# A change to a kernel

A Trainium2 kernel in Tile for eight cores. Each change is traced through the code before it is run; then its result is given, and at the end why.

## The inputs

From the reference program:

~~~python
kernel_name = 'mk_vit_tower_d1_tok_img1024_r4_cdf952'
~~~

The reference program's inputs, by name, type and shape, before any split over the cores:

~~~text
x: bfloat16 [16, 3, 256, 256]
L0_tok_scharr: bfloat16 [2, 1, 3, 3]
L0_attn_W_dq: bfloat16 [256, 64]
L0_attn_W_uq: bfloat16 [64, 256]
L0_attn_W_dkv: bfloat16 [256, 64]
L0_attn_W_uk: bfloat16 [64, 256]
L0_attn_W_uv: bfloat16 [64, 256]
L0_attn_W_o: bfloat16 [256, 256]
L0_ffn_weight: bfloat16 [256, 256]
~~~

## The kernel

This version passes the check below.

~~~python
import concourse.bass as bass
import concourse.tile as tile
from concourse import mybir
from concourse.libnrt import PhysicalAddress
from concourse.replica_groups import get_dma_mask_from_physical, logical_to_physical_core_id
F32 = mybir.dt.float32
F16 = mybir.dt.float16
BF16 = mybir.dt.bfloat16
ALU = mybir.AluOpType
ACT = mybir.ActivationFunctionType
AX = mybir.AxisListType.X
GRAY = (0.2989, 0.587, 0.114)
EPS = 1e-5
def input_shard_spec():
    return {"x": (("core_a", "core_b", "hbm"), None, None, None)}
def kernel(tc, ins, outs):
    nc = tc.nc
    x = ins["x"]
    out = outs[0]
    scharr = ins["L0_tok_scharr"]
    with (
        tc.sbuf_pool(name="const", bufs=1) as cp,
        tc.sbuf_pool(name="work", bufs=2) as wp,
        tc.sbuf_pool(name="pt", bufs=4) as ptp,
        tc.psum_pool(name="ps1", bufs=2) as ps1,
        tc.psum_pool(name="ps2", bufs=3) as ps2,
        tc.psum_pool(name="psm", bufs=1) as psm,
    ):
        with tc.manual_schedule():
            kb = cp.tile([128, 18], BF16, name="kb")
            nc.sync.dma_start(
                out=kb[:],
                in_=scharr[:, :, :, :].rearrange("e o y x -> (o e y x)").unsqueeze(0).broadcast_to([128, 18]),
            )
            X = cp.tile([128, 2, 2, 3, 256], BF16, name="X")
            Wd = cp.tile([128, 2, 2, 64], BF16, name="Wd")
            WU = cp.tile([128, 512], BF16, name="WU")
            Wo = cp.tile([128, 2, 256], BF16, name="Wo")
            Wf = cp.tile([128, 2, 256], BF16, name="Wf")
            def load_x(b):
                for r in range(2):
                    nc.sync.dma_start(
                        out=X[:, b, r],
                        in_=x[b, :, r * 128 : (r + 1) * 128, :].rearrange("c p w -> p c w"),
                    )
            load_x(0)
            nc.sync.dma_start(out=Wd[:, :, 0], in_=ins["L0_attn_W_dq"][:, :].rearrange("(t p) d -> p t d", p=128))
            nc.sync.dma_start(out=Wd[:, :, 1], in_=ins["L0_attn_W_dkv"][:, :].rearrange("(t p) d -> p t d", p=128))
            nc.sync.dma_start(out=WU[0:64, 0:256], in_=ins["L0_attn_W_uq"][:, :])
            nc.sync.dma_start(out=WU[64:128, 0:256], in_=ins["L0_attn_W_uk"][:, :])
            nc.sync.dma_start(out=WU[64:128, 256:512], in_=ins["L0_attn_W_uv"][:, :])
            load_x(1)
            nc.sync.dma_start(out=Wf[:], in_=ins["L0_ffn_weight"][:, :].rearrange("(t p) d -> p t d", p=128))
            nc.sync.dma_start(out=Wo[:], in_=ins["L0_attn_W_o"][:, :].rearrange("(t p) d -> p t d", p=128))
            pid = nc.sync.partition_id()
            warm = cp.tile([128, 1], F32, name="warm")
            nc.vector.memset(warm[:], 1.0)
            nc.scalar.activation(out=warm[:], in_=warm[:], func=ACT.Exp)
            zt = cp.tile([128, 512], BF16, name="zt")
            nc.gpsimd.memset(zt[:].bitcast(F32), 0.0)
            idf = cp.tile([128, 128], F32, name="idf")
            nc.gpsimd.memset(idf[:], 1.0)
            nc.gpsimd.affine_select(
                out=idf[:], in_=idf[:], pattern=[[1, 128]], compare_op=ALU.is_equal, fill=0.0,
                base=0, channel_multiplier=-1,
            )
            band = cp.tile([128, 3, 132], F16, name="band")
            nc.gpsimd.memset(band[:], 1.0)
            for dy in range(3):
                nc.gpsimd.affine_select(
                    out=band[:, dy], in_=band[:, dy], pattern=[[1, 132]], compare_op=ALU.is_equal,
                    fill=0.0, base=-3 + dy, channel_multiplier=-1,
                )
            G = cp.tile([128, 2, 2, 258], F16, name="G")
            nc.gpsimd.memset(G[:, :, :, 0:1], 0.0)
            nc.gpsimd.memset(G[:, :, :, 257:258], 0.0)
            T = cp.tile([128, 6, 386], F16, name="T")
            nc.vector.memset(T[:], 0.0)
            idb = cp.tile([128, 128], BF16, name="idb")
            idh = cp.tile([128, 128], F16, name="idh")
            nc.vector.tensor_copy(out=idb[:], in_=idf[:])
            nc.vector.tensor_copy(out=idh[:], in_=idf[:])
            pm = cp.tile([128, 2], F32, name="pm")
            cst = cp.tile([128, 2], F32, name="cst")
            for par in range(2):
                nc.vector.reduce_sum(
                    out=pm[:, par : par + 1], in_=idf[:].rearrange("p (j a c) -> p j a c", a=2, c=16)[:, :, par, :],
                    axis=mybir.AxisListType.XY,
                )
                nc.vector.reduce_sum(
                    out=cst[:, par : par + 1], in_=idf[:].rearrange("p (j c) -> p j c", c=32)[:, :, 16 - 16 * par], axis=AX
                )
            sel = cp.tile([128, 2, 128], F16, name="sel")
            ones = cp.tile([128, 256], F16, name="ones")
            crow = cp.tile([128, 2, 128], F16, name="crow")
            kbf = cp.tile([128, 2, 3, 3], F32, name="kbf")
            nc.vector.tensor_scalar(
                out=kbf[:].rearrange("p e y x -> p (e y x)"), in0=kb[:], scalar1=0.5, scalar2=None, op0=ALU.mult
            )
            P0 = cp.tile([128, 6, 132], F16, name="P0")
            P1 = cp.tile([128, 6, 132], F16, name="P1")
            P2 = cp.tile([128, 6, 132], F16, name="P2")
            def tap(dy, i, P, eng):
                k = kbf[:, i // 3, dy, i % 3 : i % 3 + 1]
                if eng is nc.scalar:
                    eng.activation(out=P[:, i], in_=band[:, dy], func=ACT.Copy, scale=k)
                else:
                    eng.tensor_scalar(out=P[:, i], in0=band[:, dy], scalar1=k, scalar2=None, op0=ALU.mult)
            def join_taps(e, last):
                i = slice(3 * e, 3 * e + 3)
                if last:
                    nc.vector.tensor_tensor(out=T[:, i, 128:260], in0=P0[:, i], in1=P1[:, i], op=ALU.add)
                else:
                    nc.vector.tensor_tensor(out=P1[:, i], in0=P1[:, i], in1=P2[:, i], op=ALU.add)
            t0 = [wp.tile([128, 2, 256], F32, name="t0") for b in range(2)]
            t1 = [wp.tile([128, 2, 256], F32, name="t1") for b in range(2)]
            def gray0(b, r):
                nc.scalar.mul(out=t0[b][:, r], in_=X[:, b, r, 0], mul=GRAY[0])
            def gray1(b, r):
                nc.vector.scalar_tensor_tensor(
                    out=t1[b][:, r], in0=X[:, b, r, 1], scalar=GRAY[1], in1=t0[b][:, r], op0=ALU.mult, op1=ALU.add
                )
            def gray2(b, r):
                nc.vector.scalar_tensor_tensor(
                    out=G[:, b, r, 1:257], in0=X[:, b, r, 2], scalar=GRAY[2], in1=t1[b][:, r], op0=ALU.mult,
                    op1=ALU.add,
                )
            def conv(b, gap=None):
                E = ps1.tile([128, 2, 512], F32, name="E", tag="s1")
                for e in range(2):
                    for r in range(2):
                        for dx in range(3):
                            nc.tensor.matmul(
                                E[:, r, e * 256 : e * 256 + 256], lhsT=T[:, e * 3 + dx, 130:258],
                                rhs=G[:, b, r, dx : dx + 256], start=(e == 0 and dx == 0), stop=False,
                                skip_group_check=True,
                            )
                if gap is not None:
                    gap()
                for e in range(2):
                    for dx in range(3):
                        last = e == 1 and dx == 2
                        nc.tensor.matmul(
                            E[:, 0, e * 256 : e * 256 + 256], lhsT=T[0:32, e * 3 + dx, 2:130],
                            rhs=G[0:32, b, 1, dx : dx + 256], start=False, stop=last, skip_group_check=True,
                        )
                        nc.tensor.matmul(
                            E[:, 1, e * 256 : e * 256 + 256], lhsT=T[96:128, e * 3 + dx, 258:386],
                            rhs=G[96:128, b, 0, dx : dx + 256], start=False, stop=last, skip_group_check=True,
                            tile_position=(96, 0),
                        )
                return E
            h = [cp.tile([128, 2, 256], F16, name=f"h{b}") for b in range(2)]
            hT = [None, None]
            QT, KT = [None] * 2, [None] * 2
            eps = cp.tile([128, 1], F32, name="eps")
            nc.vector.memset(eps[:], EPS)
            nhalf = cp.tile([128, 2], F32, name="nhalf")
            nc.vector.memset(nhalf[:], -0.5)
            def rstd(mv, tag):
                ve = wp.tile([128, 2], F32, name=f"ve{tag}")
                rs = wp.tile([128, 2], F32, name=f"rs{tag}")
                nc.vector.tensor_scalar(out=ve[:], in0=mv[:, :, 1], scalar1=EPS, scalar2=None, op0=ALU.add)
                nc.gpsimd.tensor_tensor(out=rs[:], in0=ve[:], in1=nhalf[:], op=ALU.pow)
                return rs
            def absolute(b, E, am, r):
                nc.scalar.activation(out=am[0][:, r], in_=E[:, r], func=ACT.Abs)
            def edge_tiles():
                return (
                    wp.tile([128, 2, 512], F16, name="a"), wp.tile([128, 2, 6], F32, name="st"),
                    wp.tile([128, 2, 2], F32, name="mv"),
                )
            def edge(b, am, r):
                nc.vector.tensor_tensor(out=h[b][:, r], in0=am[0][:, r, 0:256], in1=am[0][:, r, 256:512], op=ALU.add)
            def stat(src, am, r):
                nc.vector.bn_stats(out=am[1][:, r], in_=src[:, r])
            def aggr(am):
                for r in range(2):
                    nc.vector.bn_aggr(out=am[2][:, r], in_=am[1][:, r])
            def norm(b, am, rs):
                mv = am[2]
                hn = wp.tile([128, 2, 256], F16, name="hn")
                for r in range(2):
                    nc.vector.tensor_scalar(
                        out=hn[:, r], in0=h[b][:, r], scalar1=mv[:, r, 0:1], scalar2=rs[:, r : r + 1],
                        op0=ALU.subtract, op1=ALU.mult,
                    )
                return hn
            def transpose_h(b, hn):
                QT[b] = wp.tile([128, 2, 256], F16, name="QT")
                KT[b] = wp.tile([128, 2, 2, 256], F16, name="KT")
                hT[b] = wp.tile([128, 2, 2, 128], F16, name="hT")
                if b == 0:
                    tpt = []
                    for r in range(2):
                        tps = ps2.tile([128, 2, 128], F16, name="tps", tag="s2")
                        for t in range(2):
                            nc.tensor.transpose(tps[:, t], hn[:, r, t * 128 : (t + 1) * 128], idh[:])
                        tpt.append(tps)
                    nc.scalar.copy(out=hT[b][:, :, 0], in_=tpt[0][:])
                    nc.vector.tensor_copy(out=hT[b][:, :, 1], in_=tpt[1][:])
                else:
                    tps = ps2.tile([128, 2, 2, 128], F16, name="tps", tag="s2")
                    for r in range(2):
                        for t in range(2):
                            nc.tensor.transpose(tps[:, t, r], hn[:, r, t * 128 : (t + 1) * 128], idh[:])
                    nc.scalar.copy(out=hT[b][:], in_=tps[:])
            qkt = {}
            def project_q(b, gs, pool, tag):
                bank = pool.tile([128, 2, 256], F32, name=f"q{tag}", tag=tag)
                for g in gs:
                    qkt[b, g, 0] = bank
                    for t in range(2):
                        nc.tensor.matmul(
                            bank[:, g], lhsT=WQ[:, t, g * 128 : g * 128 + 128],
                            rhs=hT[b][:, t].rearrange("p r c -> p (r c)"), start=(t == 0), stop=(t == 1),
                        )
            def project_k(b, g, pool, tag, pars=(0, 1)):
                bank = pool.tile([128, 2, 256], F32, name=f"k{tag}", tag=tag)
                for i, par in enumerate(pars):
                    qkt[b, g, 1, par] = bank
                    o = bank[:, par]
                    nc.tensor.matmul(
                        o, lhsT=crow[:, par], rhs=ones[:], start=(i == 0), stop=False, skip_group_check=True
                    )
                    for t in range(2):
                        nc.tensor.matmul(
                            o, lhsT=WK[:, t, par, g * 128 : g * 128 + 128],
                            rhs=hT[b][:, t].rearrange("p r c -> p (r c)"), start=False, stop=(t == 1),
                            skip_group_check=True,
                        )
            def take_q(b, gs, eng=None):
                i = slice(gs[0], gs[-1] + 1)
                if eng is nc.vector:
                    eng.tensor_copy(out=QT[b][:, i], in_=qkt[b, gs[0], 0][:, i])
                else:
                    nc.scalar.copy(out=QT[b][:, i], in_=qkt[b, gs[0], 0][:, i])
            def take_k(b, g, pars=(0, 1), eng=None):
                i = slice(pars[0], pars[-1] + 1)
                if eng is nc.vector:
                    eng.tensor_copy(out=KT[b][:, g, i], in_=qkt[b, g, 1, pars[0]][:, i])
                else:
                    nc.scalar.copy(out=KT[b][:, g, i], in_=qkt[b, g, 1, pars[0]][:, i])
            def project_v(b):
                vps = ps2.tile([128, 2, 256], F32, name="vps", tag="s2")
                for r in range(2):
                    for t in range(2):
                        nc.tensor.matmul(
                            vps[:, r], lhsT=hT[b][:, t, r], rhs=WV[:, t], start=(t == 0), stop=(t == 1)
                        )
                qkt[b] = vps
            def take_v(b):
                nc.scalar.copy(out=VA[b][:, :, :, 0:16], in_=qkt[b][:].rearrange("p r (h d) -> p r h d", d=16))
            quad = lambda n: (n // 4, (n // 2) % 2, n % 2)
            s1t, s2t, mxt, r2t, ptt, ont = {}, {}, {}, {}, {}, {}
            Osb = [wp.tile([128, 2, 256], F16, name="Osb") for b in range(2)]
            def row_mm(o, lhsT, rhs, j, start, stop):
                nc.tensor.matmul(
                    o, lhsT=lhsT, rhs=rhs, start=start, stop=stop, skip_group_check=True, tile_position=(32 * j, 0)
                )
            diag = lambda ap: ap.rearrange("p (a c) -> p a c", c=128)[:, 0:3:2]
            def p1(n, half):
                b, g, par = quad(n)
                s1t[n, half] = ps1.tile([128, 2, 512], F32, name="s1", tag="s1")
                heads = [(2 * half + i, s1t[n, half][:, i, 0:384]) for i in range(2)]
                for j, o in heads:
                    rows = slice(32 * j, 32 * j + 32)
                    row_mm(diag(o), MQ[rows, 0], MK[rows], j, True, False)
                for j, o in heads:
                    rows = slice(32 * j, 32 * j + 32)
                    row_mm(o[:, 0:128], QT[b][rows, g, 0:128], KT[b][rows, g, par, 0:128], j, False, False)
                for j, o in heads:
                    rows = slice(32 * j, 32 * j + 32)
                    row_mm(o[:, 128:384], QT[b][rows, g, 128:256], KT[b][rows, g, par], j, False, True)
            def p2(n, half, wide=False):
                b, g, par = quad(n)
                if half == 0:
                    ptt[n] = ptp.tile([128, 4, 384], F16, name="PT")
                if wide:
                    s2w = ps1.tile([128, 2, 512], F32, name="s1", tag="s1")
                    heads = [(2 * half + i, s2w[:, i, 0:384]) for i in range(2)]
                else:
                    heads = [
                        (2 * half + i, ps2.tile([128, 512], F32, name="s2", tag="s2")[:, 0:384]) for i in range(2)
                    ]
                for j, o in heads:
                    rows = slice(32 * j, 32 * j + 32)
                    row_mm(diag(o), MK[rows, 0], MQ[rows], j, True, False)
                    row_mm(o[:, 0:256], KT[b][rows, g, par, 0:128], r2t[n][rows], j, False, False)
                    row_mm(o[:, 256:384], KT[b][rows, g, par, 128:256], r2t[n][rows, 128:256], j, False, True)
                s2t[n, half] = s2w[:, :, 0:384] if wide else heads
            def exps(n, half):
                if isinstance(s2t[n, half], list):
                    for j, o in s2t[n, half]:
                        nc.scalar.activation(out=ptt[n][:, j], in_=o, func=ACT.Exp, scale=64.0)
                else:
                    nc.scalar.activation(
                        out=ptt[n][:, 2 * half : 2 * half + 2], in_=s2t[n, half], func=ACT.Exp, scale=64.0
                    )
            def reduce(n, half):
                if half == 0:
                    mxt[n] = wp.tile([128, 4, 3], F32, name="mx")
                nc.vector.tensor_reduce(
                    out=mxt[n][:, 2 * half : 2 * half + 2],
                    in_=s1t[n, half][:, :, 0:384].rearrange("p s (a c) -> p s a c", c=128), axis=AX, op=ALU.max,
                    negate=True,
                )
            def negmax(n):
                c = 16 - 16 * (n % 2)
                nm = NM[n % 4]
                mx = mxt[n]
                nc.vector.tensor_copy(out=nm[:, 0, :, c], in_=mx[:, :, 0])
                nc.vector.tensor_tensor(out=nm[:, 1, :, c], in0=mx[:, :, 1], in1=mx[:, :, 2], op=ALU.min)
            def nt(n, mnt=None):
                b, g, par = quad(n)
                mnt = mb[:, 256:512] if mnt is None else mnt
                nc.tensor.matmul(
                    mnt, lhsT=sel[:, par], rhs=QT[b][:, g], start=True, stop=False, skip_group_check=True
                )
                for q in range(2):
                    nc.tensor.matmul(
                        mnt[:, q * 128 : q * 128 + 128], lhsT=NM[n % 4][:, q].rearrange("p a c -> p (a c)"),
                        rhs=idh[:], start=False, stop=True, skip_group_check=True,
                    )
                r2t[n] = wp.tile([128, 256], F16, name="R2")
                nc.scalar.copy(out=r2t[n][:], in_=mnt)
            def hold():
                for i in range(3):
                    nc.tensor.matmul(
                        mb[:, 0:120], lhsT=zt[:, 0:128], rhs=zt[:, 0:120], start=True, stop=True,
                        skip_group_check=True,
                    )
            mvt = {}
            def av(n, dummies=True, tile=None):
                b, g, par = quad(n)
                PT = ptt[n]
                mv = mb if tile is None else tile
                if len(mv.shape) == 3:
                    mvt[n] = mv[:, :, 384:452].rearrange("p q (j d) -> p q j d", j=4)
                else:
                    mvt[n] = mv[:, 0:136].rearrange("p (q j d) -> p q j d", q=2, j=4)
                if dummies:
                    hold()
                for j in range(4):
                    hg = g * 8 + 2 * j + par
                    nc.tensor.matmul(
                        mvt[n][:, 0, j], lhsT=PT[:, j, 0:128], rhs=VA[b][:, 0, hg], start=True, stop=True,
                        skip_group_check=True,
                    )
                    nc.tensor.matmul(
                        mvt[n][:, 1, j], lhsT=PT[:, j, 128:256], rhs=VA[b][:, 0, hg], start=True, stop=False,
                        skip_group_check=True,
                    )
                    nc.tensor.matmul(
                        mvt[n][:, 1, j], lhsT=PT[:, j, 256:384], rhs=VA[b][:, 1, hg], start=False,
                        stop=True, skip_group_check=True,
                    )
            rct = {}
            def recip(n):
                rct[n] = wp.tile([128, 2, 4], F32, name="rc")
                nc.vector.reciprocal(out=rct[n][:], in_=mvt[n][:, :, :, 16])
            def post(n):
                b, g, par = quad(n)
                if par == 0:
                    ont[n // 2] = wp.tile([128, 2, 4, 2, 16], F16, name="On")
                nc.vector.tensor_tensor(
                    out=ont[n // 2][:, :, :, par], in0=mvt[n][:, :, :, 0:16],
                    in1=rct[n][:].unsqueeze(3).broadcast_to([128, 2, 4, 16]), op=ALU.mult,
                )
            def otrans(u, eng=None, ops=None):
                b, g = u // 2, u % 2
                if ops is None:
                    ops = ps2.tile([128, 2, 128], F16, name="ops", tag="s2")[:]
                for q in range(2):
                    nc.tensor.transpose(ops[:, q], ont[u][:, q].rearrange("p j a c -> p (j a c)"), idh[:])
                copy = nc.scalar.copy if eng is None else eng.tensor_copy
                copy(out=Osb[b][:, g], in_=ops.rearrange("p a c -> p (a c)"))
            Ys = [None, None]
            ppt = {}
            def wo(b, g):
                if g == 0:
                    ppt[b] = ps2.tile([128, 2, 256], F32, name="pp", tag="s2")
                for q in range(2):
                    nc.tensor.matmul(
                        ppt[b][:, q], lhsT=Osb[b][:, g, q * 128 : q * 128 + 128], rhs=Woh[:, g],
                        start=(g == 0 and q == 0), stop=(g == 1), skip_group_check=True,
                    )
            bk = [{}, {}]
            def back_tiles(b):
                v = bk[b]
                v["h2"] = wp.tile([128, 2, 256], F16, name="h2")
                v["st"] = wp.tile([128, 2, 6], F32, name="stb")
                v["mv"] = wp.tile([128, 2, 2], F32, name="mvb")
                v["rs"] = wp.tile([128, 2], F32, name="rsb")
                v["nT"] = wp.tile([128, 2, 2, 128], F16, name="nT")
                Ys[b] = [wp.tile([128, 256], BF16, name=f"Y{q}") for q in range(2)]
            def back_psum(b):
                if b == 0:
                    bk[b]["tp"] = ps2.tile([128, 2, 2, 128], F16, name="tp0", tag="s2")
                else:
                    bk[b]["pp"] = [ps2.tile([128, 256], F32, name="pp1", tag="s2") for q in range(2)]
            def transpose_wo(tr):
                wt = tr[:, 0:256].bitcast(F16).rearrange("p (t c) -> p t c", t=2)
                for t in range(2):
                    for g in range(2):
                        nc.tensor.transpose(
                            wt[:, t, g * 128 : g * 128 + 128], Woh[:, g, t * 128 : t * 128 + 128], idh[:]
                        )
                return wt
            def compose_wo():
                ws = ps1.tile([128, 2, 512], F32, name="ws", tag="s1")[:, 0].rearrange("p (g c) -> p g c", g=2)
                for g in range(2):
                    for t in range(2):
                        nc.tensor.matmul(
                            ws[:, g], lhsT=WoT[:, t, g * 128 : g * 128 + 128], rhs=ST[:, t],
                            start=(g == 0 and t == 0), stop=(t == 1), skip_group_check=True,
                        )
                return ws
            def transpose_raw(tr):
                hp = tr[:, 256:512].bitcast(F16).rearrange("p (t r c) -> p t r c", t=2, r=2)
                for r in range(2):
                    for t in range(2):
                        nc.tensor.transpose(hp[:, t, r], h[1][:, r, t * 128 : (t + 1) * 128], idh[:])
                return hp
            def ffn_tile(b):
                bk[b]["fp"] = ps1.tile([128, 2, 512], F32, name="fp", tag="s1")[:, 0].rearrange("p (q c) -> p q c", q=2)
            def ffn_part(lhs, rhs, first, last):
                for q in range(2):
                    for t in range(2) if rhs is ST else (last,):
                        nc.tensor.matmul(
                            bk[1]["fp"][:, q], lhsT=lhs[:, t, q * 128 : q * 128 + 128], rhs=rhs[:, t],
                            start=(first and q == 0 and t == 0), stop=(last == 1), skip_group_check=True,
                        )
            def residual():
                for q in range(2):
                    nc.tensor.matmul(
                        bk[1]["pp"][q][:], lhsT=idh[:], rhs=h[1][:, q], start=True, stop=False, skip_group_check=True
                    )
            def wo1(g):
                for q in range(2):
                    nc.tensor.matmul(
                        bk[1]["pp"][q][:], lhsT=Osb[1][:, g, q * 128 : q * 128 + 128], rhs=Woh[:, g], start=False,
                        stop=(g == 1), skip_group_check=True,
                    )
            def back_h2(b, q):
                nc.vector.tensor_tensor(out=bk[b]["h2"][:, q], in0=ppt[b][:, q], in1=h[b][:, q], op=ALU.add)
            def back_t(b, q):
                for t in range(2):
                    nc.tensor.transpose(
                        bk[b]["tp"][:, q, t], bk[b]["h2"][:, q, t * 128 : (t + 1) * 128], idh[:]
                    )
            def back_nt(b, q, copy):
                copy(out=bk[b]["nT"][:, q], in_=bk[b]["tp"][:, q])
            def back_stats(b, q):
                v = bk[b]
                nc.vector.bn_stats(out=v["st"][:, q], in_=v["h2"][:, q])
            def back_rstd(b):
                v = bk[b]
                for q in range(2):
                    nc.vector.bn_aggr(out=v["mv"][:, q], in_=v["st"][:, q])
                ve = wp.tile([128, 2], F32, name="veb")
                nc.vector.tensor_scalar(out=ve[:], in0=v["mv"][:, :, 1], scalar1=EPS, scalar2=None, op0=ALU.add)
                nc.gpsimd.tensor_tensor(out=v["rs"][:], in0=ve[:], in1=nhalf[:], op=ALU.pow)
            def back_root(q):
                v = bk[1]
                nc.vector.bn_aggr(out=v["mv"][:, q], in_=v["st"][:, q])
                sd = wp.tile([128, 1], F32, name="sd")
                nc.scalar.activation(out=sd[:], in_=v["mv"][:, q, 1:2], func=ACT.Sqrt, bias=eps[:])
                return sd
            def back_ffn(b, q):
                for t in range(2):
                    nc.tensor.matmul(
                        bk[b]["fp"][:, q], lhsT=bk[b]["nT"][:, q, t], rhs=ST[:, t], start=(t == 0), stop=(t == 1)
                    )
            def back_y(b, q):
                v = bk[b]
                nc.vector.scalar_tensor_tensor(
                    out=Ys[b][q][:], in0=v["fp"][:, q], scalar=v["rs"][:, q : q + 1], in1=v["h2"][:, q], op0=ALU.mult,
                    op1=ALU.add,
                )
            wz = psm.tile([128, 512], F32, name="wz", tag="mb")
            def spin(n):
                for i in range(n):
                    nc.tensor.matmul(wz[:], lhsT=zt[:, 0:128], rhs=zt[:], start=True, stop=True)
            spin(12)
            for i in range(6):
                tap(1, i, P1, nc.vector)
            for i in range(4):
                tap(2, i, P2, nc.gpsimd)
            for i in range(2):
                tap(0, i, P0, nc.scalar)
            gray0(0, slice(0, 1))
            tap(0, 2, P0, nc.scalar)
            gray0(0, slice(1, 2))
            for i in range(4, 6):
                tap(2, i, P2, nc.scalar)
            for i in range(3, 6):
                tap(0, i, P0, nc.scalar)
            gray1(0, slice(0, 1))
            gray2(0, slice(0, 1))
            gray1(0, slice(1, 2))
            gray2(0, slice(1, 2))
            join_taps(0, False)
            join_taps(1, False)
            join_taps(0, True)
            join_taps(1, True)
            nc.vector.tensor_tensor(out=pm[:], in0=pm[:], in1=cst[:], op=ALU.add)
            for par in range(2):
                nc.vector.tensor_scalar(
                    out=sel[:, par], in0=idh[:], scalar1=pm[:, par : par + 1], scalar2=None, op0=ALU.mult
                )
            nc.gpsimd.memset(crow[:], 0.0)
            nc.gpsimd.memset(ones[:], 1.0)
            for par in range(2):
                nc.gpsimd.memset(
                    crow[0:1, par].rearrange("p (j c) -> p j c", c=32)[:, :, 16 - 16 * par : 17 - 16 * par], 1.0
                )
            WK = cp.tile([128, 2, 2, 256], F16, name="WK")
            nc.gpsimd.memset(WK[:].bitcast(F32), 0.0)
            mf = cp.tile([128, 2, 4, 32], BF16, name="mf")
            for side, (tail, fills) in enumerate(
                (
                    (0.0, (2.0**-49, 2.0**-16, 2.0**17, 2.0**50, 0.0)),
                    (-(2.0**70), (-(2.0**27), -(2.0**-6), -(2.0**-39), -(2.0**-72), 0.0)),
                )
            ):
                nc.gpsimd.memset(mf[:, side], tail)
                for n, fill in enumerate(fills):
                    nc.gpsimd.affine_select(
                        out=mf[:, side], in_=mf[:, side], pattern=[[0, 4], [-4, 32]], compare_op=ALU.is_ge, fill=fill,
                        base=-(4 - n), channel_multiplier=1,
                    )
            NM = [cp.tile([128, 2, 4, 32], F16, name=f"NM{i}") for i in range(4)]
            for i in range(4):
                nc.gpsimd.memset(NM[i][:].bitcast(F32), 0.0)
            VA = [cp.tile([128, 2, 16, 17], F16, name=f"VA{b}") for b in range(2)]
            for b in range(2):
                nc.gpsimd.memset(VA[b][:, :, :, 16:17], 1.0)
            tp = ps2.tile([128, 2, 128], BF16, name="tp", tag="s2")
            for t in range(2):
                nc.tensor.transpose(tp[:, t], Wd[:, t].rearrange("p a d -> p (a d)"), idb[:])
            WdT = cp.tile([128, 2, 128], BF16, name="WdT")
            nc.scalar.copy(out=WdT[:], in_=tp[:])
            WQ = cp.tile([128, 2, 256], F16, name="WQ")
            WV = cp.tile([128, 2, 256], F16, name="WV")
            E0 = conv(0)
            wq = ps2.tile([128, 2, 256], F32, name="wq", tag="s2")
            wk = [ps2.tile([128, 512], F32, name="wk", tag="s2") for t in range(2)]
            for t in range(2):
                nc.tensor.matmul(wk[t][:], lhsT=WdT[64:128, t], rhs=WU[64:128], start=True, stop=True)
            for t in range(2):
                nc.tensor.matmul(wq[:, t], lhsT=WdT[0:64, t], rhs=WU[0:64, 0:256], start=True, stop=True)
            gray0(1, slice(0, 1))
            gray0(1, slice(1, 2))
            sg0 = cp.tile([128, 2, 256], F16, name="sg0")
            sg = cp.tile([128, 2, 256], F16, name="sg")
            sgs = cp.tile([128, 2], F32, name="sgs")
            for r in range(2):
                gray1(1, slice(r, r + 1))
                gray2(1, slice(r, r + 1))
            nc.vector.tensor_scalar(out=sg0[:], in0=Wf[:], scalar1=0.0, scalar2=None, op0=ALU.is_lt)
            mps = ps2.tile([128, 2, 128], BF16, name="mps", tag="s2")
            def transpose_mask():
                for side in range(2):
                    nc.tensor.transpose(mps[:, side], mf[:, side].rearrange("p a c -> p (a c)"), idb[:])
            E1 = conv(1, transpose_mask)
            MQ = cp.tile([128, 2, 128], BF16, name="MQ")
            MK = cp.tile([128, 2, 128], BF16, name="MK")
            ST = cp.tile([128, 2, 256], F16, name="ST")
            def sign(ob):
                nc.vector.scalar_tensor_tensor(
                    out=sg[:, ob], in0=Wf[:, ob], scalar=0.0, in1=sg0[:, ob], op0=ALU.is_gt, op1=ALU.subtract,
                    accum_out=sgs[:, ob : ob + 1],
                )
            def center_sign():
                nc.gpsimd.tensor_scalar(out=sgs[:], in0=sgs[:], scalar1=1.0 / 256.0, scalar2=None, op0=ALU.mult)
                for ob in range(2):
                    nc.gpsimd.tensor_scalar(
                        out=sg[:, ob], in0=sg[:, ob], scalar1=sgs[:, ob : ob + 1], scalar2=None, op0=ALU.subtract
                    )
            def transpose_sign():
                sps = ps2.tile([128, 2, 2, 128], F16, name="sps", tag="s2")
                for ib in range(2):
                    for ob in range(2):
                        nc.tensor.transpose(sps[:, ib, ob], sg[:, ob, ib * 128 : (ib + 1) * 128], idh[:])
                nc.scalar.copy(out=ST[:], in_=sps[:].rearrange("p a b c -> p a (b c)"))
            am0, am1 = edge_tiles(), edge_tiles()
            for r in range(2):
                absolute(0, E0, am0, r)
            sign(0)
            heads = lambda ap: ap.rearrange("p (n a c) -> p n a c", a=2, c=16)
            for par in range(2):
                for t in range(2):
                    nc.scalar.copy(
                        out=heads(WK[:, t, par])[:, :, par], in_=heads(wk[t][:, 0:256])[:, :, par]
                    )
            for t in range(2):
                nc.scalar.copy(out=WV[:, t], in_=wk[t][:, 256:512])
            nc.scalar.mul(out=WQ[:], in_=wq[:], mul=0.25 / 64)
            edge(0, am0, 0)
            stat(h[0], am0, 0)
            edge(0, am0, 1)
            stat(h[0], am0, 1)
            aggr(am0)
            rs0 = rstd(am0[2], "a")
            nc.vector.tensor_copy(out=MQ[:], in_=mps[:, 0:1].broadcast_to([128, 2, 128]))
            nc.vector.tensor_copy(out=MK[:], in_=mps[:, 1:2].broadcast_to([128, 2, 128]))
            sign(1)
            hn0 = norm(0, am0, rs0)
            absolute(1, E1, am1, 0)
            spin(2)
            edge(1, am1, 0)
            transpose_h(0, hn0)
            absolute(1, E1, am1, 1)
            project_k(0, 0, ps2, "s2", (0,))
            project_q(0, (0,), ps2, "s2")
            project_k(0, 0, psm, "mb", (1,))
            stat(h[1], am1, 0)
            take_k(0, 0, (0,))
            take_q(0, (0,), nc.vector)
            edge(1, am1, 1)
            take_k(0, 0, (1,))
            stat(h[1], am1, 1)
            aggr(am1)
            Woh = cp.tile([128, 2, 256], F16, name="Woh")
            nc.gpsimd.tensor_copy(out=Woh[:], in_=Wo[:])
            WoT = cp.tile([128, 2, 256], F16, name="WoT")
            WoS = cp.tile([128, 2, 256], F16, name="WoS")
            hR = cp.tile([128, 2, 2, 128], F16, name="hR")
            every = [[cp.tile([128, 8, 256], BF16, name=f"every{b}{q}") for q in range(2)] for b in range(2)]
            pieces = [(0, 0), (0, 1), (1, 0), (1, 1)]
            def gather():
                with tc.collective(
                    replica_groups=[list(range(8))], shared_outs=[every[b][q][:] for b, q in pieces], sems=4
                ) as cc:
                    for arm in tc.SwitchCoreId([mybir.EngineType.Pool], n=128):
                        rank = arm.logical % 8
                        base = arm.logical - rank
                        dst = PhysicalAddress.from_phys(logical_to_physical_core_id(base), node_id=arm.pa.node_id)
                        if rank != 0:
                            mask = get_dma_mask_from_physical(int(arm) % 128, logical_to_physical_core_id(base))
                            for sem, (b, q) in zip(cc.sems, pieces):
                                cc.remote_dma(
                                    every[b][q][:, rank], Ys[b][q][:], remote_sem=sem, pid=dst.pnc,
                                    routing_id=dst.rid, dma_engine_mask=mask,
                                )
                        else:
                            inc = 0
                            for o in range(1, 8):
                                m = get_dma_mask_from_physical(logical_to_physical_core_id(base + o), int(arm) % 128)
                                inc += bin(m).count("1")
                            cc.wait_entry_barrier(synchronizes=[every[b][q][:] for b, q in pieces])
                            for sem, (b, q) in zip(cc.sems, pieces):
                                cc.wait_inc(sem, inc, acquire=[every[b][q][:]])
            ov = out[:, :, :].rearrange("(c b) (r p) w -> b r p c w", b=2, p=128)
            def store():
                with tc.If(pid == 0):
                    for b in range(2):
                        for q in range(2):
                            nc.sync.dma_start(out=ov[b, q, :, 0], in_=Ys[b][q][:])
                        for q in range(2):
                            nc.sync.dma_start(out=ov[b, q, :, 1:8], in_=every[b][q][:, 1:8])
            p1(0, 0)
            p1(0, 1)
            for n in range(8):
                if n == 1:
                    mb = psm.tile([128, 512], F32, name="mb")
                if n >= 1:
                    nt(n - 1)
                reduce(n, 0)
                if n >= 2:
                    p2(n - 2, 1)
                    exps(n - 2, 1)
                if n < 7:
                    p1(n + 1, 0)
                else:
                    tr = ps1.tile([128, 2, 512], F32, name="tr", tag="s1")[:, 0]
                    wt = transpose_wo(tr)
                    hp = transpose_raw(tr)
                reduce(n, 1)
                negmax(n)
                if n >= 4:
                    recip(n - 4)
                    post(n - 4)
                if n == 0:
                    project_k(0, 1, ps2, "s2")
                    project_q(0, (1,), ps2, "s2")
                    project_v(0)
                    take_k(0, 1)
                    take_q(0, (1,))
                    take_v(0)
                    rs1 = rstd(am1[2], "a")
                    center_sign()
                if n < 7:
                    p1(n + 1, 1)
                if 3 <= n < 7:
                    av(n - 3, False, s1t[n + 1, 1])
                if n >= 1:
                    hold()
                if n == 1:
                    hn1 = norm(1, am1, rs1)
                    transpose_h(1, hn1)
                if n == 2:
                    project_k(1, 0, ps2, "s2")
                    take_k(1, 0)
                    project_q(1, (0, 1), ps2, "s2")
                    take_q(1, (0, 1))
                if n == 3:
                    transpose_sign()
                if n == 4:
                    project_k(1, 1, ps2, "s2")
                    take_k(1, 1)
                if n == 6:
                    otrans(0)
                if n == 7:
                    otrans(1)
                    project_v(1)
                    take_v(1)
                if n >= 1:
                    p2(n - 1, 0)
                    exps(n - 1, 0)
            back_tiles(0)
            back_tiles(1)
            nt(7, ps1.tile([128, 2, 512], F32, name="s1", tag="s1")[:, 0, 0:256])
            av(4, False, mb)
            recip(4)
            post(4)
            nc.vector.tensor_copy(out=hR[:], in_=hp)
            nc.vector.tensor_copy(out=WoT[:], in_=wt)
            wo(0, 0)
            wo(0, 1)
            p2(6, 1)
            exps(6, 1)
            for half in range(2):
                p2(7, half, True)
                exps(7, half)
            nc.scalar.activation(out=warm[:], in_=warm[:], func=ACT.Sqrt)
            for q in range(2):
                back_h2(0, q)
            back_psum(0)
            for q in range(2):
                back_t(0, q)
            for q in range(2):
                back_stats(0, q)
            back_rstd(0)
            for q in range(2):
                back_nt(0, q, nc.vector.tensor_copy)
            av(5, False, mb)
            av(6, False, mb[:, 136:272])
            rc56 = wp.tile([128, 2, 2, 4], F32, name="rc56")
            nc.vector.reciprocal(
                out=rc56[:], in_=mb[:, 0:272].rearrange("p (n q j d) -> p n q j d", n=2, q=2, j=4)[:, :, :, :, 16]
            )
            for n in (5, 6):
                rct[n] = rc56[:, n - 5]
                post(n)
            ops2 = ps2.tile([128, 2, 128], F16, name="ops", tag="s2")[:]
            bk[0]["fp"] = ps2.tile([128, 2, 256], F32, name="fp0", tag="s2")
            for q in range(2):
                back_ffn(0, q)
            back_y(0, 0)
            av(7, False, ps1.tile([128, 2, 512], F32, name="av7", tag="s1")[:, 0])
            recip(7)
            post(7)
            otrans(2, nc.vector, ops2)
            ws = compose_wo()
            otrans(3, nc.vector, mb[:, 384:512].bitcast(F16).rearrange("p (q c) -> p q c", q=2))
            nc.scalar.copy(out=WoS[:], in_=ws)
            back_y(0, 1)
            back_psum(1)
            residual()
            wo1(0)
            wo1(1)
            ffn_tile(1)
            ffn_part(hR[:].rearrange("p t r c -> p t (r c)"), ST, True, 0)
            ffn_part(Osb[1], WoS, False, 0)
            ffn_part(Osb[1], WoS, False, 1)
            v = bk[1]
            sd = [None, None]
            nc.scalar.copy(out=v["h2"][:, 1], in_=v["pp"][1][:])
            nc.vector.bn_stats(out=v["st"][:, 0], in_=v["pp"][0][:])
            nc.scalar.copy(out=v["h2"][:, 0], in_=v["pp"][0][:])
            sd[0] = back_root(0)
            nc.vector.bn_stats(out=v["st"][:, 1], in_=v["pp"][1][:])
            sd[1] = back_root(1)
            for q in range(2):
                nc.vector.reciprocal(out=v["rs"][:, q : q + 1], in_=sd[q][:])
                back_y(1, q)
            gather()
            store()
~~~

## The check

Each version is built for the chip and then run in the instruction-level simulator with its race detector on. The run must end, and the outputs must be finite and agree with the reference within bounds. A version can fail by a data race, a semaphore race, a deadlock, NaN or inf, wrong values, a read of memory that it has not written, or a refusal by the build. The simulator fills memory that was never written with NaN and refuses most reads of bytes that still belong to an earlier tile. Tile gives a tile its slot at its first write; tiles of one tag take their slots in the order in which the code first writes them, while other ready work may be reordered; a deadlock over slots is found when the kernel is built.

## Change 1, to the kernel above

~~~diff
--- before.py
+++ after.py
@@ -662,21 +662,16 @@
                             nc.sync.dma_start(out=ov[b, q, :, 1:8], in_=every[b][q][:, 1:8])
             p1(0, 0)
             p1(0, 1)
+            reduce(0, 0)
+            p1(1, 0)
             for n in range(8):
                 if n == 1:
                     mb = psm.tile([128, 512], F32, name="mb")
                 if n >= 1:
                     nt(n - 1)
-                reduce(n, 0)
                 if n >= 2:
                     p2(n - 2, 1)
                     exps(n - 2, 1)
-                if n < 7:
-                    p1(n + 1, 0)
-                else:
-                    tr = ps1.tile([128, 2, 512], F32, name="tr", tag="s1")[:, 0]
-                    wt = transpose_wo(tr)
-                    hp = transpose_raw(tr)
                 reduce(n, 1)
                 negmax(n)
                 if n >= 4:
@@ -697,23 +692,32 @@
                     av(n - 3, False, s1t[n + 1, 1])
                 if n >= 1:
                     hold()
-                if n == 1:
-                    hn1 = norm(1, am1, rs1)
-                    transpose_h(1, hn1)
                 if n == 2:
                     project_k(1, 0, ps2, "s2")
                     take_k(1, 0)
                     project_q(1, (0, 1), ps2, "s2")
                     take_q(1, (0, 1))
+                if n < 7:
+                    reduce(n + 1, 0)
+                if n < 6:
+                    p1(n + 2, 0)
+                elif n == 6:
+                    tr = ps1.tile([128, 2, 512], F32, name="tr", tag="s1")[:, 0]
+                    wt = transpose_wo(tr)
+                    hp = transpose_raw(tr)
+                if n == 1:
+                    hn1 = norm(1, am1, rs1)
+                    transpose_h(1, hn1)
+                if n == 4:
+                    transpose_sign()
                 if n == 3:
-                    transpose_sign()
-                if n == 4:
                     project_k(1, 1, ps2, "s2")
                     take_k(1, 1)
                 if n == 6:
                     otrans(0)
                 if n == 7:
                     otrans(1)
+                if n == 5:
                     project_v(1)
                     take_v(1)
                 if n >= 1:
~~~

### Trace

1. Hunks in order.
 - Before the loop: `reduce(0, 0)` and `p1(1, 0)` added (ps1 tag "s1", `mxt[0]`).
 - In the loop: `reduce(n, 0)` and the `p1(n + 1, 0)`/`tr` branch leave the top.
 - After the n==2 projections: `reduce(n + 1, 0)`, then `p1(n + 2, 0)` for n<6, or `tr`, `wt`, `hp` at n==6.
 - `norm`/`transpose_h(1)` stays at n==1 but follows that block. `transpose_sign` goes from n==3 to 4, `project_k(1, 1)`/`take_k` from 4 to 3, `project_v(1)`/`take_v` from 7 to 5 (ps2 tag "s2").

2. Coverage. `reduce(k,0)` runs at k=0 before the loop and at k=n+1 for n=0..6, so 0..7 once each. `p1(k,0)` runs for 0 and 1 before the loop and n+2=2..7 inside. `p1(k,1)` is still 0 before the loop and n+1=1..7. No index is missed or doubled.

3. Slots of "s1" (two slots, two banks each). First writes: [0,0] A, [0,1] B, [1,0] A after `reduce(0,0)`. At n=0, `reduce(0,1)` frees B for [1,1]; `reduce(1,0)` then frees A for [2,0]. At n=3, `p1(4,1)` takes B once `reduce(3,1)` has run, `reduce(4,0)` frees A, and [5,0] takes it. Each releasing reader stands earlier in code than the next first write, so no cycle arises here.

4. Could `av` hold B too long? At n=3 `av(0, False, s1t[4, 1])` puts results in columns 384:452 of B. Their readers are `recip(0)` and `post(0)` at n=4, printed before `p1(5,1)`. The last trip of this kind is `av(3)` in s1t[7,1] at n=6, read at n=7. The next user of B is the tile passed to `nt(7, ...)` after the loop. Ordered.

5. `tr` at n=6: can it find a slot? s1t[7,0], written at n=5, is read by `reduce(7,0)` just before. `tr` takes A while s1t[7,1] holds B, and nothing in n=7 asks ps1 for a tile. After the loop `nt(7)` takes B. The copies to `hR` and `WoT` precede the wide `p2(7, ...)` tiles, so A is free in code order. `Woh`, `h[1]` and `idh` are written before the loop. `wt` and `hp` are disjoint halves of one bank; they are transposes that never accumulate, so cleared bits cost nothing.

6. Do the earlier `p1` calls have operands? `p1(1,0)` is b=0, g=0, par=1: `take_k(0, 0, (1,))` precedes. `p1(2,0)` at the end of n=0 is g=1: `take_k(0, 1)` and `take_q(0, (1,))` stand earlier in n=0. `p1(4,0)` at n=2 is the first of b=1: `QT[1]` and `KT[1]` are created by `transpose_h(1)` at n=1 and filled by the n==2 block, which precedes the new call. `p1(6,0)` at n=4 needs `KT[1]` g=1; `project_k(1, 1)` at n==3 supplies it. Without that shift these bytes would be unwritten; the shift closes it.

7. Maxima. `mx` has two work buffers. `reduce(n+1,0)` opens its tile after `negmax(n)` has read the earlier one, and `negmax(n+1)` follows both halves. `nt(n-1)` still reads `NM[(n-1) % 4]` after `negmax(n-1)`.

8. "s2" with three slots. `sps` at n=4, the K bank at n=3 and `vps` at n=5 are each evacuated by the next line. `p2` opens two tiles and `exps` follows directly. `tps` at n=1 is copied inside `transpose_h`. In the loop, no first write waits on a reader printed later. `ST` is first used after the loop, and `VA[1]` first in `av(4)` after it, both later than n=4 and n=5.

9. In-order engines at n=1: PE has `nt(0)`, `p1(2,1)`, `hold`, `p1(3,0)`, the transposes, `p2(0,0)`. VectorE has `reduce(1,1)`, `negmax(1)`, `reduce(2,0)`, `norm`. `p1(3,0)` waits on `reduce(2,0)`, which waits on PE work from n=0; the transposes wait on `norm`. All edges point backwards.

10. Bank sharing. The Trainium skill's PSUM page says different row tiles may not write one bank at once. `p1` gives each head j its own bank, and A's reuse passes through a VectorE `reduce`, so two such writes do not meet. The neighbours `hold` (mb) and `p2` (ps2) use other banks. `av` after `p1(n+1,1)` keeps its place, with its groups opened after that `p1` closes.

11. Weighing: no fault found. The riskiest new access is `p1(6,0)` reading `KT[1]` g=1 at n=4, closed by `take_k(1, 1)` at n==3. The forecast is a pass with unchanged arithmetic.

Verdict before the run: it passes the check (chance of passing: 90 in 100).

### Result

The version passed the check.

## Why change 1 passed

A near version read memory that it had not written, or went out of bounds:

~~~text
concourse.bass_interp.WorkerFailure: Worker process crashed during simulation: 1 (exit code 1), 2 (exit code 1), 3 (exit code 1), 4 (exit code 1), 5 (exit code 1), 6 (exit code 1), 7 (exit code 1), 8 (exit code 1)
Worker 1 raised RuntimeError: Attempt to read data for sbuf tensor QT_527 (id: 83) accessed memory that's uninitialized
(The other workers' errors are in this exception's `raised`, and on stderr.)
~~~

From that version to this one:

~~~diff
--- before.py
+++ after.py
@@ -693,4 +693,9 @@
                 if n >= 1:
                     hold()
+                if n == 2:
+                    project_k(1, 0, ps2, "s2")
+                    take_k(1, 0)
+                    project_q(1, (0, 1), ps2, "s2")
+                    take_q(1, (0, 1))
                 if n < 7:
                     reduce(n + 1, 0)
@@ -704,12 +709,7 @@
                     hn1 = norm(1, am1, rs1)
                     transpose_h(1, hn1)
-                if n == 2:
-                    project_k(1, 0, ps2, "s2")
-                    take_k(1, 0)
-                    project_q(1, (0, 1), ps2, "s2")
-                    take_q(1, (0, 1))
+                if n == 4:
+                    transpose_sign()
                 if n == 3:
-                    transpose_sign()
-                if n == 4:
                     project_k(1, 1, ps2, "s2")
                     take_k(1, 1)
@@ -718,4 +718,5 @@
                 if n == 7:
                     otrans(1)
+                if n == 5:
                     project_v(1)
                     take_v(1)
~~~

The change issues `p1(n + 2, 0)` a trip earlier than before, so the easiest break is a score matmul that reads queries or keys no earlier line has written. For trip 2 the call is `p1(4, 0)`, with `quad(4)` = (1, 0, 0). It reads `QT[b][rows, g, 0:128]` and `KT[b]` for b=1. `transpose_h(1, hn1)` at n==1 only makes those tile objects. `take_k(1, 0)` and `take_q(1, (0, 1))` at n==2 fill the bytes, and here they stand above the call.

In the near version that n==2 block stood below `p1(n + 2, 0)`. The message says a read of `QT_527` met uninitialized memory. The message names no instruction, but the reader is `p1(4, 0)`: in that version every other read of `QT` stands below the `take_q` that fills its bytes.

The near version had a second such read: `project_k(1, 1)` at n==4 came after `p1(6, 0)`, which is g=1 and reads `KT[1][:, 1]`. Here `if n == 3:` puts `take_k(1, 1)` a trip earlier. That fault alone was not run.

The rule comes from the code and the message: a read printed before its writer gets no dependency on it, so the bytes are still unwritten. In the kernel before the change, `p1(4, 0)` stood in trip 3 and `p1(6, 0)` in trip 5, each after the lines that fill its operands.

On a chip. No chip run of this version is shown, and a pass in the simulator leaves that open.

The trace in hindsight. The forecast was right. Step 6 decided it: it matched the early `p1` calls that first read new query or key bytes with their writers and found both shifts that matter, the n==2 block ahead of `p1(4, 0)` and `take_k(1, 1)` ahead of `p1(6, 0)`. The near version's `QT` message bears out the first; the second has no run of its own. The pass also settles, for the build and simulator, the slot questions of steps 3, 4, 5 and 8: "s1" with two slots and `tr` taken at n=6 did not deadlock. Step 11 names `p1(6, 0)` as the riskiest access, while the run near by stopped on `QT`, which only the earlier `p1(4, 0)` reads too soon. No step rested on left-out lines.

To carry over. When a pipelined loop issues a consumer one trip earlier, list the tile slices each early call reads and check that the lines filling them are printed above it, in the same trip or before; a tile object made earlier is not yet written.
